# A change to a kernel

A Trainium2 kernel in raw Bass. Each change is traced through the code before it is run; then its result is given, and at the end why.

## The inputs

The reference program's inputs, by name, type and shape:

~~~text
x: float32 [128, 32, 512]
itok_B_78_3631: int32 [128]
itok_B_0_15: int32 [128]
itok_B_2_6: int32 [128]
L0_cond_log_dt: float32 [32]
L0_cond_C: float32 [32, 64, 2]
L0_cond_log_A_real: float32 [32, 64]
L0_cond_A_imag: float32 [32, 64]
L0_cond_D: float32 [32]
L1_cond_weights: float32 [16, 32, 32]
L2_cond_weights: float32 [16, 32, 32]
L3_cond_W_gate: float32 [1376, 512]
L3_cond_W_up: float32 [1376, 512]
L3_cond_W_down: float32 [512, 1376]
L3_cond_A_gate: float32 [1, 16, 16, 512]
L3_cond_B_gate: float32 [1, 16, 1376, 16]
L3_cond_A_up: float32 [1, 16, 16, 512]
L3_cond_B_up: float32 [1, 16, 1376, 16]
L3_cond_A_down: float32 [1, 16, 16, 1376]
L3_cond_B_down: float32 [1, 16, 512, 16]
~~~

## The kernel

This version passes the check below. Parts that the changes do not touch are left out, as marked.

~~~python
import math
from contextlib import ExitStack
import concourse.bass as bass
from concourse import mybir
ALU = mybir.AluOpType
ACT = mybir.ActivationFunctionType
F32 = mybir.dt.float32
F32R = mybir.dt.float32r
I32 = mybir.dt.int32
SP, ACTE = mybir.EngineType.SP, mybir.EngineType.Activation
B, C, T = 128, 32, 512
NS = 64
NCOND = 16
F = 1376
NA, RANK = 16, 16
P = 128
KT = T // P
FT = -(-F // P)
FTAIL = F - (FT - 1) * P
FP = FT * P
UI, UN = 32, T // 32
GB = P // C
NG = 2
BB = NG * GB
TB = BB * C
NBLK = B // BB
WGU = 2 * KT * FP
TN = GB * C
NT = B // GB
PAIRS = ((8, 11), (0, 4), (4, 8))
FW = {q: min(b * P, F) - a * P for q, (a, b) in enumerate(PAIRS)}
NAG = 2 * GB * RANK
KW = 2 * F + NAG
OFF_U = F + NAG
NAD = GB * RANK
DW = NAD + T + NAD
DH = (NAD + T) // 2
WA, WAD, WB, WBD = RANK * 2 * KT, RANK * FT, FT * 2 * P, T
WDJ = ((0, 4), (4, 8), (8, 11))
NW = 2 * KT + len(WDJ)
ROUND = 12582912.0
PIC = 3.1415925
# ... lines 43 to 46 left out
K_ID, K_BLK = 0, 128
K_N = 384
K_T, K_PU, K_PV, K_S = 0, 512, 528, 560
K_PN = 568
NTP = 4
NUW = 6
NWE, NUE, NUF = 6, 10, 14
NW_KF, NW_T, NW_MLP = 4, 40, 30
UCOLS, VCOLS = C * UN, C * UI
X_SB = UCOLS
X_SBH = UCOLS + C
X_V = UCOLS + 2 * C
X_COS = X_V + VCOLS
X_CB = X_COS + UCOLS
X_N = X_CB + C
def cond_resid_kernel(nc, xT, x, lens, idx, ssm, dskip, cst, cstp, w1t, w2, wall, ta, tad, tb, tbd, out):
    kpad = nc.dram_tensor("kpad", (C, P + T), F32, kind="Internal").ap()
    x1p = nc.dram_tensor("x1p", (B * C, T), F32, kind="Internal").ap()
    tm_d = nc.dram_tensor("tm_d", (NCOND, C, 2, C), F32, kind="Internal").ap()
    x1p_bct = x1p.rearrange("(b c) t -> b c t", c=C)
    ctx = ExitStack()
    with ctx:
        def sem(name):
            return ctx.enter_context(nc.semaphore(name))
        def sbin(stack):
            return lambda name, shape, dt=F32: stack.enter_context(nc.sbuf_tensor(name, shape, dt))
        ps = ctx.enter_context(nc.psum_tensor("ps", [P, 8, 512], F32))
        gub = [ps[:, n, :] for n in range(4)]
        atp = ps[:, 4, :]
        misc = ps[:, 5, :]
        acc = [ps[:, 6 + n, 0:DH] for n in range(2)]
# ... lines 78 to 80 left out
        def split_buffers(name, shape):
            hi = sbin(ctx)(name + "_hi", shape, F32R)
            with ExitStack() as raw_only:
                raw = sbin(raw_only)(name + "_raw", shape)
            return hi, raw, sbin(ctx)(name + "_lo", shape, F32R)
# ... lines 86 to 93 left out
        wbd = sb("wbd", [P, 2, 2, P], F32R)
# ... lines 95 to 116 left out
        adraw = sb("adraw", [P, GB * WAD])
        x1_hi, xa, x1_lo = split_buffers("x1", [P, T])
        x1s = [x1_hi, x1_lo]
        xb = sb("xb", [P, T])
        prep = ExitStack()
        sb = sbin(prep)
# ... lines 123 to 130 left out
        zer = sb("zer", [C, P])
        kf = sb("kf", [UN, C, UI])
        prep.close()
        conv = ExitStack()
        sb = sbin(conv)
        tr = sb("tr", [P, NTP, 2, T])
        yo = sb("yo", [P, 2, 2, T])
        ux = sb("ux", [P, C // 2 - 2 * NUW, 2, KT * B])
        conv.close()
        sb = sbin(ctx)
        brs.append(sb("braw1", [P, 4 * 2 * P]))
        bst = sb("bst", [P, 2, 4 * 2 * P], F32R)
        bdst = sb("bdst", [P, T], F32R)
        x3n = sb("x3n", [P, 2, T])
        x3s = [sb("x3_hi", [P, KT, TN], F32R), sb("x3_lo", [P, KT, TN], F32R)]
        x3m = sb("x3m", [P, T])
        act_t = sb("act_t", [P, T])
        ats = [sb("at_hi", [P, T], F32R), sb("at_lo", [P, T], F32R)]
        tm = sb("tm", [P, 2, P])
        ts2 = [sb("t_hi", [P, 2, P], F32R), sb("t_lo", [P, 2, P], F32R)]
        tr2 = sb("tr2", [P, 2, P])
        tdm = sb("tdm", [P, P])
        tdr = sb("tdr", [P, P])
        tds = [sb("td_hi", [P, P], F32R), sb("td_lo", [P, P], F32R)]
        outb = sb("outb", [P, T])
        names = """pk cst cstp small lens w12 zer kf kout wm wms tst tt0 tt1 tt2 tt3 x0
            a1 da dch ph tg kuv kps whi wlo wlv y
            ev yst0 yst1 wz msk
            xin xsum x1hi x1lo wbd x3mm x3n x3t x3hi x3lo
            ag aghi aglo ad adhi adlo b0 b1 bhi blo bd bdhi bdlo
            bfree la tm tmt thi2 tlo2 x3k gu silu mul att atv dn ahi alo td tdm tdt tdhi tdlo accd evac ost""".split() + [
            f"wl{n}" for n in range(NW)] + [f"u{q}" for q in range(C // 2)]
        s = {n: sem("s_" + n) for n in names}
        def at(eng, value):
            return value if isinstance(value, int) else eng.snap(value)
        ident = cs[:, K_ID:K_ID + P]
        tvals = csp[:, K_T:K_T + T]
        def u_pair(q):
            return (ub[:, q] if q < NUW else ua[:, q - NUW] if q < 2 * NUW else ux[:, q - 2 * NUW])
        def load_toeplitz(eng, q):
            src = kpad[2 * q:2 * q + 2, 0:T]
            src = bass.AP(src.tensor, src.offset, [[1, P], [P + T, 2], [1, T]])
            eng.dma_start(tr[:, q % NTP], src).then_inc(s[f"tt{q % NTP}"], 16)
        def load_u(eng, q):
            eng.dma_start(u_pair(q), xT[2 * q:2 * q + 2].rearrange("c p w -> p c w")).then_inc(s[f"u{q}"], 16)
        def entries(engine, i, which, count, lo, hi):
            row = ixs[0:1, bass.ds((i * 2 + which) * BB + lo, hi - lo)]
            _, values = nc.values_load_multi_w_load_instructions(row, engines=(engine,), min_val=0, max_val=count - 1)
            return [bass.ds(v, 1) for v in values]
        pu = csp[:, K_PU:K_PU + UN]
        pv = csp[:, K_PV:K_PV + UI]
        def outer(eng, dst, col, powers, n):
            return eng.tensor_tensor(dst.rearrange("p (h n) -> p h n", n=n),
                                     sm[:, col, :].unsqueeze(2).to_broadcast([P, C, n]),
                                     powers.unsqueeze(1).to_broadcast([P, C, n]), ALU.mult)
        def at_end(n):
            return x3s[n][:].rearrange("p k n -> p (k n)")
        def w_part(gate_up, down, n):
            if n < 2 * KT:
                u, k = n // KT, n % KT
                return gate_up[:, k, u * OFF_U:u * OFF_U + F]
            j0, j1 = WDJ[n - 2 * KT]
            return down[:, j0:j1, NAD:NAD + T]
        def w_hbm(n):
            if n < 2 * KT:
                return wall[:, n * FP:n * FP + F]
            j0, j1 = WDJ[n - 2 * KT]
            return wall[:, WGU + j0 * T:WGU + j1 * T].rearrange("p (j t) -> p j t", t=T)
        def ad_slot(tile, p):
            o = (NAD + T) * p
            return tile[:, :, o:o + NAD]
        def ag_view(tile, u):
            o = F + u * NAD
            return tile[:, :, o:o + NAD].rearrange("p k (b r) -> p k b r", r=RANK)
        def ag_from(u):
            return agraw[:].rearrange("p (b r u k) -> p u k b r", b=GB, u=2, k=KT)[:, u]
        def ad_view(tile, p):
            return ad_slot(tile, p).rearrange("p j (b r) -> p j b r", r=RANK)
        def ad_from():
            return adraw[:].rearrange("p (b r j) -> p j b r", b=GB, j=FT)
        def b_view(p, q):
            n = PAIRS[q][1] - PAIRS[q][0]
            return bst[:, (p + q) % 2, 0:n * 2 * P].rearrange("p (u j f) -> p j u f", u=2, f=P)
        def b_from(p, q):
            n = PAIRS[q][1] - PAIRS[q][0]
            return brs[(p + q) % 2][:, 0:n * 2 * P].rearrange("p (j u f) -> p j u f", u=2, f=P)
        block = ctx.enter_context(nc.Block())
        @block.sync
        def _(sp):
# ... lines 220 to 227 left out
            def load_w(n):
                sp.dma_start(w_part(wg_raw, wd_raw, n), w_hbm(n)).then_inc(s[f"wl{n}"], 16)
# ... lines 230 to 236 left out
            def load_wbd(t, e, p):
                if t is not None:
                    sp.wait_ge(s["x3mm"], t)
                for b in range(GB):
                    p0, p1 = b * C, (b + 1) * C
                    sp.dma_start(wbd[p0:p1, p, :, p0:p1].bitcast(F32), tm_d[e[b]].rearrange("a c l d -> (a c) l d")
                                 ).then_inc(s["wbd"], 16)
            def load_x(t):
                row = at(sp, t * TN)
                sp.wait_ge(s["x3mm"], t)
                sp.dma_start(xa[:], x1p[bass.ds(row, TN), :]).then_inc(s["xin"], 16)
                sp.dma_start(xb[:], x[bass.ds(row, TN), :]).then_inc(s["xin"], 16)
            def load_ag(t, e, first=False):
                if not first:
                    sp.wait_ge(s["aglo"], t)
                for b in range(GB):
                    sp.dma_start(agraw[:, b * WA:(b + 1) * WA], ta[e[b]].rearrange("a p w -> (a p) w")
                                 ).then_inc(s["ag"], 16)
            def load_ad(t, e, first=False):
                if not first:
                    sp.wait_ge(s["adlo"], t)
                for b in range(GB):
                    sp.dma_start(adraw[:, b * WAD:(b + 1) * WAD], tad[e[b]].rearrange("a p w -> (a p) w")
                                 ).then_inc(s["ad"], 16)
            def load_b(t, e, p, q, free=None):
                if free is not None:
                    sp.wait_ge(s["blo"], free)
                    sp.sem_inc(s["bfree"], 1)
                o, w = PAIRS[q][0] * 2 * P, (PAIRS[q][1] - PAIRS[q][0]) * 2 * P
                for b in range(GB):
                    rows = tb[e[b], :, o:o + w].rearrange("a k w -> (a k) w")
                    sp.dma_start(brs[(p + q) % 2][b * 2 * RANK:(b + 1) * 2 * RANK, 0:w],
                                 rows.unsqueeze(1).to_broadcast([RANK, 2, w])).then_inc(s[f"b{(p + q) % 2}"], 16)
            def load_bd(t, e, first=False):
                if not first:
                    sp.wait_ge(s["bdlo"], t)
                for b in range(GB):
                    rows = tbd[e[b]].rearrange("a k w -> (a k) w")
                    sp.dma_start(bdraw[b * 2 * RANK:(b + 1) * 2 * RANK, :],
                                 rows.unsqueeze(1).to_broadcast([RANK, 2, T])).then_inc(s["bd"], 16)
            def store_out(t):
                row = at(sp, t * TN)
                sp.wait_ge(s["evac"], t + 1)
                sp.dma_start(out[bass.ds(row, TN), :], outb[:]).then_inc(s["ost"], 16)
            def mix_data(t, e, p):
                load_x(t)
                load_wbd(t - 1, e, p)
            def tile_io(t, p, here, there, mixes, first=False, last=False):
                if not last:
                    load_ag(t + 1, there)
# ... lines 287 to 294 left out
                if not last:
                    load_b(t + 1, there, 1 - p, 1, t * 3 + 3)
                    load_bd(t + 1, there)
            def block_entries(i, last=False):
                return (entries(SP, i, 0, NA, 0, BB), None if last else entries(SP, i + 1, 0, NA, 0, GB),
                        None if last else entries(SP, i + 1, 1, NCOND, 0, BB))
            def block_io(i, of, first=False, last=False):
                here, there, mixes = of
                tile_io(i * 2, 0, here[0:GB], here[GB:], None if last else mixes[0:GB], first=first)
                tile_io(i * 2 + 1, 1, here[GB:], there, None if last else mixes[GB:], last=last)
# ... lines 305 to 317 left out
            def alongside(q):
# ... lines 319 to 323 left out
                if q == NUW + 1:
                    load_wbd(None, mixes[0:GB], 0)
                    sp.dma_start(xb[:], x[0:TN, :]).then_inc(s["x0"], 16)
                if q == NUW + 2:
                    load_ag(0, here[0:GB], True)
# ... lines 329 to 332 left out
                if q == NUW + 5:
                    load_bd(0, here[0:GB], True)
                    sp.wait_ge(s["wbd"], 16 * GB)
                    load_wbd(None, mixes[GB:], 1)
            def to_tile(c):
                sp.dma_start(xa[c:P:C, :], yo[0:GB, c // 2 % 2, c % 2, :]).then_inc(s["x0"], 16)
            def store_y(q):
                sp.dma_start(x1p_bct[:, 2 * q:2 * q + 2, :], yo[:, q % 2]).then_inc(s[f"yst{q % 2}"], 16)
            for q in range(C // 2 - 2):
                sp.wait_ge(s["ev"], 2 * q + 2)
                store_y(q)
                if q + NTP < C // 2:
                    load_toeplitz(sp, q + NTP)
                alongside(q)
            sp.wait_ge(s["ev"], C - 2)
            store_y(C // 2 - 2)
            to_tile(C - 4)
# ... lines 350 to 352 left out
            for b in range(GB):
                sp.dma_start(xa[b * C:b * C + C - 4, :], x1p[b * C:b * C + C - 4, :]).then_inc(s["x0"], 16)
            sp.wait_ge(s["ev"], C - 1)
            to_tile(C - 2)
            sp.wait_ge(s["ev"], C)
            to_tile(C - 1)
            store_y(C // 2 - 1)
# ... lines 360 to 368 left out
            for n, cols in enumerate((slice(0, DH), slice(DH, T))):
                sp.wait_ge(s["evac"], NT + n)
                sp.dma_start(out[(NT - 1) * TN:NT * TN, cols], outb[:, cols]).then_inc(s["ost"], 16)
            sp.wait_ge(s["ost"], 16 * (NT + 1))
        @block.gpsimd
        def _(pool):
            nc.gpsimd.memset(zer[:], 0.0).then_inc(s["zer"], 1)
            nc.gpsimd.memset(wbd[:].bitcast(F32), 0.0).then_inc(s["wz"], 1)
            def w_low(n):
                pool.wait_ge(s["whi"], n + 1)
                nc.gpsimd.tensor_tensor(w_part(wg_lo, wd_lo, n), w_part(wg_raw, wd_raw, n),
                                        w_part(wg_hi, wd_hi, n).bitcast(F32), ALU.subtract).then_inc(s["wlo"], 1)
            pool.wait_ge(s["kf"], 1)
            for n in (0, 1, 2, 3, 4, 5, 8, 9, 10):
                w_low(n)
            sub = nc.gpsimd.tensor_tensor
            def x_sum(t):
                pool.wait_ge(s["xin"], t * 32)
                sub(xa[:], xa[:], xb[:], ALU.add).then_inc(s["xsum"], 1)
            def x1_low(t):
                pool.wait_ge(s["x1hi"], t + 1)
                sub(x1_lo[:], xa[:], x1_hi[:].bitcast(F32), ALU.subtract).then_inc(s["x1lo"], 1)
            def ag_low(t):
                pool.wait_ge(s["aghi"], t + 1)
                for u in range(2):
                    last = sub(ag_view(wg_lo, u), ag_from(u), ag_view(wg_hi, u).bitcast(F32), ALU.subtract)
                last.then_inc(s["aglo"], 1)
            def ad_low(t, p):
                pool.wait_ge(s["adhi"], t + 1)
                sub(ad_view(wd_lo, p), ad_from(), ad_view(wd_hi, p).bitcast(F32), ALU.subtract).then_inc(s["adlo"], 1)
            def b_low(t, p, q):
                pool.wait_ge(s["bhi"], t * 3 + q + 1)
                v = b_view(p, q)
                sub(v, b_from(p, q), v.bitcast(F32), ALU.subtract).then_inc(s["blo"], 1)
            def bd_low(t):
                pool.wait_ge(s["bdhi"], t + 1)
                sub(bdst[:], bdraw[:], bdst[:].bitcast(F32), ALU.subtract).then_inc(s["bdlo"], 1)
            ag_low(0)
            ad_low(0, 0)
            b_low(0, 0, 0)
            def tile_lows(t, p, last=False):
                if not last:
                    x_sum(t + 1)
                    x1_low(t + 1)
                b_low(t, p, 1)
                if not last:
                    ag_low(t + 1)
                b_low(t, p, 2)
                bd_low(t)
                if not last:
                    ad_low(t + 1, 1 - p)
                    b_low(t + 1, 1 - p, 0)
# ... lines 421 to 426 left out
        def _(act):
            def w_high(chunks):
                for n in chunks:
                    act.wait_ge(s[f"wl{n}"], 16)
                    nc.scalar.activation(w_part(wg_hi, wd_hi, n), w_part(wg_raw, wd_raw, n), ACT.Copy
                                         ).then_inc(s["whi"], 1)
# ... lines 433 to 447 left out
            wm3 = wmp.rearrange("c (s d) -> c s d", d=C)
            nc.scalar.activation(wms[:, :, 0, :].bitcast(F32R), wm3, ACT.Copy).then_inc(s["wms"], 1)
            w_high(range(1, NWE))
            act.wait_ge(s["kf"], 1)
# ... lines 452 to 455 left out
            copy = nc.scalar.activation
            def x1_high(t):
                act.wait_ge(s["xsum"], t + 1)
                copy(x1_hi[:], xa[:], ACT.Copy).then_inc(s["x1hi"], 1)
            def x3_copy(t):
                act.wait_ge(s["x3mm"], t + 1)
                copy(x3m[:], misc, ACT.Copy).then_inc(s["x3n"], 1)
            def x3_keep(t, p, free=None):
                act.wait_ge(s["x3n"], t + 1)
                if free is not None:
                    act.wait_ge(s["evac"], free)
                copy(x3n[:, p, :], x3m[:], ACT.Copy).then_inc(s["x3k"], 1)
            def x3_high(t, free=None):
                act.wait_ge(s["x3t"], t + 1)
                if free is not None:
                    act.wait_ge(s["gu"], free)
                copy(x3s[0][:].rearrange("p k n -> p (k n)"), misc, ACT.Copy).then_inc(s["x3hi"], 1)
            def ag_high(t, first=False):
                act.wait_ge(s["ag"], (t + 1) * 16 * GB)
                if not first:
                    act.wait_ge(s["la"], t)
                for u in range(2):
                    last = copy(ag_view(wg_hi, u), ag_from(u), ACT.Copy)
                last.then_inc(s["aghi"], 1)
            def ad_high(t, p, free=None):
                act.wait_ge(s["ad"], (t + 1) * 16 * GB)
                if free is not None:
                    act.wait_ge(s["td"], free)
                copy(ad_view(wd_hi, p), ad_from(), ACT.Copy).then_inc(s["adhi"], 1)
            def b_high(t, p, q, free=None):
                slot = (p + q) % 2
                act.wait_ge(s[f"b{slot}"], (t * 3 + q - slot) * 8 * GB + 16 * GB)
                if free is not None:
                    act.wait_ge(s["gu"], free)
                copy(b_view(p, q), b_from(p, q), ACT.Copy, scale=odd[:, 0:1]).then_inc(s["bhi"], 1)
            def bd_high(t, first=False):
                act.wait_ge(s["bd"], (t + 1) * 16 * GB)
                if not first:
                    act.wait_ge(s["accd"], t)
                copy(bdst[:], bdraw[:], ACT.Copy, scale=odd[:, 0:1]).then_inc(s["bdhi"], 1)
            def silu(t, p, q):
                w = FW[q]
                act.wait_ge(s["gu"], t * 3 + q + 1)
                copy(act_t[:, 0:w], gub[2 * ((p + q) % 2)][:, 0:w], ACT.Silu).then_inc(s["silu"], 1)
            def a_high(t, q, to=None):
                n = PAIRS[q][1] - PAIRS[q][0]
                if q == 0:
                    act.wait_ge(s["att"], t + 1)
                elif to is not None:
                    act.wait_ge(s["att"], NT + 1)
                else:
                    act.wait_ge(s["dn"], t * 2 + q)
                    act.wait_ge(s["atv"], t * 2 + q)
                copy((ats[0] if to is None else to)[:, 0:n * P], atp[:, 0:n * P], ACT.Copy).then_inc(s["ahi"], 1)
            def t_high(t):
                act.wait_ge(s["tmt"], t + 1)
                copy(ts2[0][:], tr2[:], ACT.Copy).then_inc(s["thi2"], 1)
            def td_high(t):
                act.wait_ge(s["tdt"], t + 1)
                copy(tds[0][:], tdr[:], ACT.Copy).then_inc(s["tdhi"], 1)
            ag_high(0, True)
            ad_high(0, 0)
            act.wait_ge(s["msk"], 1)
            nc.scalar.activation(silu1[:], odd[:], ACT.Silu)
            x1_high(0)
            act.wait_ge(s["y"], C)
            act.wait_ge(s["yst0"], 16 * C // 4)
            act.wait_ge(s["yst1"], 16 * C // 4)
            b_high(0, 0, 0)
            x3_copy(0)
            x3_high(0)
            x3_keep(0, 0)
            def tile_act(t, p, first=False, last=False):
                if not first:
                    silu(t - 1, 1 - p, 2)
                if not last:
                    x1_high(t + 1)
                if not first:
                    a_high(t - 1, 2)
                t_high(t)
                if not last:
                    x3_copy(t + 1)
                b_high(t, p, 1, None if first else t * 3)
                silu(t, p, 0)
                if not last:
                    ag_high(t + 1)
                a_high(t, 0)
                if not first:
                    td_high(t - 1)
                b_high(t, p, 2, t * 3 + 1)
                silu(t, p, 1)
                bd_high(t, first)
                if not last:
                    x3_keep(t + 1, 1 - p, None if first else t)
                    ad_high(t + 1, 1 - p, None if first else t)
                    b_high(t + 1, 1 - p, 0, t * 3 + 2)
                a_high(t, 1)
                if not last:
                    x3_high(t + 1, t * 3 + 3)
            tile_act(0, 0, first=True)
            tile_act(1, 1)
            with act.Fori(1, NBLK - 1) as i:
                tile_act(i * 2, 0)
                tile_act(i * 2 + 1, 1)
            tile_act(NT - 2, 0)
            tile_act(NT - 1, 1, last=True)
            silu(NT - 1, 1, 2)
            a_high(NT - 1, 2, at_end(0))
            td_high(NT - 1)
        @block.vector
        def _(dve):
            chain = [0]
            def link(ins):
                chain[0] += 1
                ins.then_inc(s["dch"], 1)
                dve.wait_ge(s["dch"], chain[0])
            V = nc.vector
            def w_low(n):
                dve.wait_ge(s["whi"], n + 1)
                V.tensor_tensor(w_part(wg_lo, wd_lo, n), w_part(wg_raw, wd_raw, n),
                                w_part(wg_hi, wd_hi, n).bitcast(F32), ALU.subtract).then_inc(s["wlv"], 1)
            def v(n):
                return sm[:, n, :]
            DT, EA, A_, BI, TH = 0, 1, 2, 3, 4
            aim, cr, ci = pk[:, 2, :], pk[:, 3, :], pk[:, 4, :]
            dve.wait_ge(s["pk"], 16)
            ek, er, eq, e0 = sm[:, 5:7, :], sm[:, 7:9, :], sm[:, 9:11, :], sm[:, 11:13, :]
            link(V.tensor_scalar(e0, pk[:, 0:2, :], 87.0, -87.0, ALU.min, ALU.max))
            link(V.tensor_scalar(ek, e0, 1.0 / math.log(2.0), ROUND, ALU.mult, ALU.add))
            link(V.tensor_scalar(ek, ek, -ROUND, None, ALU.add))
            link(V.scalar_tensor_tensor(out=er, in0=ek, scalar=-L1, in1=e0, op0=ALU.mult, op1=ALU.add))
# ... lines 587 to 625 left out
            def pair(n):
                return sm[:, n:n + 2, :]
            def twice(a):
                return a.unsqueeze(1).to_broadcast([P, 2, C])
# ... lines 630 to 670 left out
            V.tensor_tensor(wms[:, :, 1, :].bitcast(F32R), wmp.rearrange("c (s d) -> c s d", d=C),
                            wms[:, :, 0, :], ALU.subtract).then_inc(s["wms"], 1)
            for n in range(2):
                dve.wait_ge(s["kps"], n + 1)
# ... lines 675 to 678 left out
            d0 = kf[0:1, :, 0:1].rearrange("i h j -> i (h j)")
            V.tensor_tensor(d0, d0, dsk[:], ALU.add).then_inc(s["kf"], 1)
            link(V.tensor_scalar(atp[:, 2 * P:3 * P], ident, 0.0, None, ALU.mult))
            link(V.tensor_reduce(odd[:], ident.rearrange("p (n e) -> p n e", e=2)[:, :, 1:2], mybir.AxisListType.XY, ALU.add))
# ... lines 683 to 686 left out
            for h in range(C):
# ... lines 688 to 691 left out
                if q >= 2:
                    dve.wait_ge(s[f"yst{q % 2}"], 16 * (q // 2))
                V.tensor_tensor(yo[:, q % 2, h % 2, :], yp[h % 4], mk[:], ALU.mult).then_inc(s["ev"], 1)
            tt = V.tensor_tensor
            def x3_low(t):
                dve.wait_ge(s["x3hi"], t + 1)
                tt(x3s[1][:].rearrange("p k n -> p (k n)"), misc, x3s[0][:].rearrange("p k n -> p (k n)").bitcast(F32),
                   ALU.subtract).then_inc(s["x3lo"], 1)
            def turn(to, of, blocks):
                for i, j in blocks:
                    rows, cols = slice(i * C, (i + 1) * C), slice(j * C, (j + 1) * C)
                    last = V.transpose(to[cols].rearrange("f (k n) -> f k n", n=P)[:, :, rows],
                                       of[rows].rearrange("n (k f) -> n k f", f=P)[:, :, cols])
                return last
            GRID = [(i, j) for i in range(GB) for j in range(GB)]
            def x3_turn(t, part, done=False):
                dve.wait_ge(s["x3n"], t + 1)
                last = turn(misc, x3m[:], part)
                if done:
                    last.then_inc(s["x3t"], 1)
            def a_turn(t, q):
                dve.wait_ge(s["mul"], t * 3 + q + 1)
                turn(atp, act_t[:], GRID).then_inc(s["atv"], 1)
            def t_mask(t, p):
                dve.wait_ge(s["la"], t + 1)
                dup = [2, NAD, 2]
                tt(tm[:].rearrange("p u (n e) -> p u n e", e=2),
                   gub[2 * (p % 2)][:, FW[0]:FW[0] + NAG].rearrange("p (u n) -> p u n", u=2).unsqueeze(3).to_broadcast([P] + dup),
                   mask[:].unsqueeze(1).unsqueeze(3).to_broadcast([P] + dup), ALU.mult).then_inc(s["tm"], 1)
            def t_turn(t):
                dve.wait_ge(s["tm"], t + 1)
                V.transpose(tr2[:].rearrange("p u n -> p (u n)"), tm[:].rearrange("p u n -> p (u n)")
                            ).then_inc(s["tmt"], 1)
            def td_turn(t):
                dve.wait_ge(s["tdm"], t + 1)
                V.transpose(tdr[:], tdm[:]).then_inc(s["tdt"], 1)
            def t_low(t):
                dve.wait_ge(s["thi2"], t + 1)
                tt(ts2[1][:], tr2[:], ts2[0][:].bitcast(F32), ALU.subtract).then_inc(s["tlo2"], 1)
            def act_mul(t, p, q):
                w = FW[q]
                dve.wait_ge(s["silu"], t * 3 + q + 1)
                tt(act_t[:, 0:w], act_t[:, 0:w], gub[2 * ((p + q) % 2) + 1][:, 0:w], ALU.mult).then_inc(s["mul"], 1)
            def a_low(t, q, to=None):
                n = PAIRS[q][1] - PAIRS[q][0]
                hi, lo = to or ats
                dve.wait_ge(s["ahi"], t * 3 + q + 1)
                tt(lo[:, 0:n * P], atp[:, 0:n * P], hi[:, 0:n * P].bitcast(F32), ALU.subtract
                   ).then_inc(s["alo"], 1)
            def td_mask(t, p):
                dve.wait_ge(s["td"], t + 1)
                cols = acc[0][:, 0:NAD] if p == 0 else acc[1][:, DH - NAD:DH]
                dup = [NAD, 2]
                tt(tdm[:].rearrange("p (n e) -> p n e", e=2), cols.unsqueeze(2).to_broadcast([P] + dup),
                   mask[:].unsqueeze(2).to_broadcast([P] + dup), ALU.mult).then_inc(s["tdm"], 1)
            def td_low(t):
                dve.wait_ge(s["tdhi"], t + 1)
                tt(tds[1][:], tdr[:], tds[0][:].bitcast(F32), ALU.subtract).then_inc(s["tdlo"], 1)
            def out_sum(t, p, stored=None):
                dve.wait_ge(s["accd"], t + 1)
                dve.wait_ge(s["x3k"], t + 1)
                if stored is not None:
                    dve.wait_ge(s["ost"], stored)
                cut = DH - NAD if p == 0 else DH
                left = acc[0][:, NAD:DH] if p == 0 else acc[0]
                right = acc[1] if p == 0 else acc[1][:, 0:DH - NAD]
                tt(outb[:, 0:cut], left, x3n[:, p, 0:cut], ALU.add)
                tt(outb[:, cut:T], right, x3n[:, p, cut:T], ALU.add).then_inc(s["evac"], 1)
            dve.wait_ge(s["x0"], 16 * (5 + GB))
            tt(xa[:], xa[:], xb[:], ALU.add).then_inc(s["xsum"], 1)
            dve.wait_ge(s["x1hi"], 1)
            tt(x1_lo[:], xa[:], x1_hi[:].bitcast(F32), ALU.subtract).then_inc(s["x1lo"], 1)
            x3_low(0)
            def tile_dve(t, p, first=False, second=False, last=False):
                if not first:
                    act_mul(t - 1, 1 - p, 2)
                    a_turn(t - 1, 2)
                t_mask(t, p)
                t_turn(t)
                if not first:
                    a_low(t - 1, 2)
                t_low(t)
                if not last:
                    x3_turn(t + 1, GRID[0:8])
                act_mul(t, p, 0)
                if not last:
                    x3_turn(t + 1, GRID[8:16], True)
                if not first:
                    td_mask(t - 1, 1 - p)
                    td_turn(t - 1)
                a_low(t, 0)
                if not first:
                    td_low(t - 1)
                    out_sum(t - 1, 1 - p, None if second else (t - 1) * 16)
                act_mul(t, p, 1)
                a_turn(t, 1)
                a_low(t, 1)
                if not last:
                    x3_low(t + 1)
            tile_dve(0, 0, first=True)
            tile_dve(1, 1, second=True)
            with dve.Fori(1, NBLK - 1) as i:
                tile_dve(i * 2, 0)
                tile_dve(i * 2 + 1, 1)
            tile_dve(NT - 2, 0)
            tile_dve(NT - 1, 1, last=True)
            act_mul(NT - 1, 1, 2)
            a_low(NT - 1, 2, (at_end(0), at_end(1)))
            td_mask(NT - 1, 1)
            td_turn(NT - 1)
            td_low(NT - 1)
            dve.wait_ge(s["x3k"], NT)
            dve.wait_ge(s["ost"], (NT - 1) * 16)
            for n, (bank, cols) in enumerate(((acc[0], slice(0, DH)), (acc[1][:, 0:DH - NAD], slice(DH, T)))):
                dve.wait_ge(s["accd"], NT + n)
                tt(outb[:, cols], bank, x3n[:, 1, cols], ALU.add).then_inc(s["evac"], 1)
        @block.tensor
        def _(pe):
            mm = nc.tensor.matmul
            pe.wait_ge(s["w12"], 32)
            pe.wait_ge(s["cst"], 16)
            idc = cs[0:C, K_ID:K_ID + C]
            for c in range(NCOND):
                o = wmp[:, c * C:(c + 1) * C]
                mm(o, w1s[:, c, :], w2s[:, c, :], start=True, stop=False)
                mm(o, w1s[:, c, :], idc, start=False, stop=False)
                mm(o, idc, w2s[:, c, :], start=False, stop=False)
                last = mm(o, idc, idc, start=False, stop=True)
            last.then_inc(s["wm"], 1)
            pe.wait_ge(s["kuv"], 1)
            for h in range(C):
                n, o = h // (C // 2), h % (C // 2) * UI
                last = mm(kp[n][:, o:o + UI], kk[:, h * UN:(h + 1) * UN],
                          xs[:, X_V + h * UI:X_V + (h + 1) * UI], start=True, stop=True)
                if (h + 1) % (C // 2) == 0:
                    last.then_inc(s["kps"], 1)
            PASSES = ((0, 0), (0, 1), (1, 0))
            def keep_warm(bank, n):
                for _ in range(n):
                    mm(bank[:, 0:2 * P], wg_hi[:, 0, 0:P], wg_hi[:, 0, 0:2 * P], start=True, stop=True)
            pe.wait_ge(s["whi"], 1)
            pe.wait_ge(s["wms"], 2)
            keep_warm(misc, NW_KF)
            pe.wait_ge(s["kf"], 1)
            keep_warm(misc, NW_T)
            for h in range(C):
                q = h // 2
                if h % 2 == 0:
                    pe.wait_ge(s[f"u{q}"], 16)
                    pe.wait_ge(s[f"tt{q % NTP}"], 16 * (q // NTP) + 16)
                if h >= 4:
                    pe.wait_ge(s["ev"], h - 3)
                for c in range(KT):
                    last = mm(yp[h % 4][:, c * P:T], u_pair(q)[:, h % 2, c * P:(c + 1) * P],
                              tr[:, q % NTP, h % 2, 0:T - c * P], start=(c == 0), stop=(c == KT - 1))
                last.then_inc(s["y"], 1)
            wgs = [wg_hi, wg_lo]
            wds = [wd_hi, wd_lo]
            def mix(t, p):
                pe.wait_ge(s["x1hi"], t + 1)
                pe.wait_ge(s["wbd"], (t + 1) * 16 * GB)
                mm(misc, wbd[:, p, 0, :], x1_hi[:], start=True, stop=False)
                mm(misc, wbd[:, p, 1, :], x1_hi[:], start=False, stop=False)
                pe.wait_ge(s["x1lo"], t + 1)
                mm(misc, wbd[:, p, 0, :], x1_lo[:], start=False, stop=True).then_inc(s["x3mm"], 1)
            def chunk(p, q, u):
                bank = gub[2 * ((p + q) % 2) + u]
                w = FW[q]
                o = u * OFF_U + PAIRS[q][0] * P
                n = w + NAG if (q == 0 and u == 0) else w
                for k in range(KT):
                    for a, b in PASSES:
                        last = mm(bank[:, 0:n], x3s[a][:, k, :], wgs[b][:, k, o:o + n],
                                  start=(k == 0 and a + b == 0), stop=False, skip_group_check=True)
                return last
            def lora_b(t, p, q):
                pe.wait_ge(s["blo"], t * 3 + q + 1)
                w = FW[q]
                n = (PAIRS[q][1] - PAIRS[q][0]) * P
                for u in range(2):
                    for a in range(2):
                        last = mm(gub[2 * ((p + q) % 2) + u][:, 0:w], ts2[a][:, u, :],
                                  bst[:, (p + q) % 2, u * n:u * n + w], start=False, stop=(a == 1),
                                  skip_group_check=True)
                last.then_inc(s["gu"], 1)
            def a_turn(t, q):
                pe.wait_ge(s["mul"], t * 3 + q + 1)
                j0, j1 = PAIRS[q]
                for j in range(j0, j1):
                    m = P if j < FT - 1 else FTAIL
                    o = (j - j0) * P
                    last = nc.tensor.transpose(atp[0:m, o:o + P], act_t[:, o:o + m], ident)
                last.then_inc(s["att"], 1)
            def down(t, p, q, blocks=None):
                pe.wait_ge(s["alo"], t * 3 + q + 1)
                j0, j1 = PAIRS[q]
                for j in range(j0, j1) if blocks is None else blocks:
                    m = P if j < FT - 1 else FTAIL
                    for a, b in PASSES:
                        for h in range(2):
                            o = NAD * p + h * DH
                            last = mm(acc[h], ats[a][0:m, (j - j0) * P:(j - j0 + 1) * P], wds[b][0:m, j, o:o + DH],
                                      start=(q == 0 and j == j0 and a + b == 0), stop=False, skip_group_check=True)
                if blocks is None:
                    last.then_inc(s["td" if q == 2 else "dn"], 1)
            def down_half(h, blocks):
                j0 = PAIRS[2][0]
                o = NAD + h * DH
                for j in blocks:
                    for a, b in PASSES:
                        last = mm(acc[h], at_end(a)[:, (j - j0) * P:(j - j0 + 1) * P], wds[b][:, j, o:o + DH],
                                  start=False, stop=False, skip_group_check=True)
                return last
            def lora_b_down(t, p):
                pe.wait_ge(s["tdlo"], t + 1)
                pe.wait_ge(s["bdlo"], t + 1)
                cut = DH - NAD if p == 0 else DH
                left = acc[0][:, NAD:DH] if p == 0 else acc[0]
                right = acc[1] if p == 0 else acc[1][:, 0:DH - NAD]
                for a in range(2):
                    mm(left, tds[a][:], bdst[:, 0:cut], start=False, stop=(a == 1), skip_group_check=True)
                    last = mm(right, tds[a][:], bdst[:, cut:T], start=False, stop=(a == 1), skip_group_check=True)
                last.then_inc(s["accd"], 1)
            keep_warm(atp, NW_MLP)
            mix(0, 0)
            keep_warm(atp, 6)
            pe.wait_ge(s["x3n"], 1)
            for k in range(KT):
                last = nc.tensor.transpose(misc[:, k * P:(k + 1) * P], x3m[:, k * P:(k + 1) * P], ident)
            last.then_inc(s["x3t"], 1)
            keep_warm(atp, 12)
            pe.wait_ge(s["ev"], C)
            pe.wait_ge(s["wlo"], 6)
            pe.wait_ge(s["wlv"], 2)
            def tile_pe(t, p, first=False, last=False):
                pe.wait_ge(s["x3lo"], t + 1)
                pe.wait_ge(s["aglo"], t + 1)
                chunk(p, 0, 0).then_inc(s["la"], 1)
                chunk(p, 0, 1)
                if not last:
                    mix(t + 1, 1 - p)
                if not first:
                    pe.wait_ge(s["mul"], t * 3)
                chunk(p, 1, 0)
                pe.wait_ge(s["tlo2"], t + 1)
                lora_b(t, p, 0)
                if not first:
                    down(t - 1, 1 - p, 2)
                a_turn(t, 0)
                chunk(p, 1, 1)
                if not first:
                    lora_b_down(t - 1, 1 - p)
                lora_b(t, p, 1)
                chunk(p, 2, 0)
                if not first:
                    pe.wait_ge(s["evac"], t)
                else:
                    pe.wait_ge(s["wlo"], 9)
                pe.wait_ge(s["adlo"], t + 1)
                down(t, p, 0)
                chunk(p, 2, 1)
                lora_b(t, p, 2)
                if not last:
                    down(t, p, 1)
            tile_pe(0, 0, first=True)
            tile_pe(1, 1)
            with pe.Fori(1, NBLK - 1) as i:
                tile_pe(i * 2, 0)
                tile_pe(i * 2 + 1, 1)
            tile_pe(NT - 2, 0)
            tile_pe(NT - 1, 1, last=True)
            j0, j1 = PAIRS[1]
            down(NT - 1, 1, 1, range(j0, j0 + 2))
            a_turn(NT - 1, 2)
            down(NT - 1, 1, 1, range(j0 + 2, j1))
            pe.wait_ge(s["alo"], NT * 3)
            j0, j1 = PAIRS[2]
            down_half(1, range(j0, j1)).then_inc(s["td"], 1)
            down_half(0, range(j0, j0 + 2))
            down_half(0, range(j0 + 2, j1))
            pe.wait_ge(s["tdlo"], NT)
            pe.wait_ge(s["bdlo"], NT)
            for bank, cols in ((acc[0], slice(0, DH)), (acc[1][:, 0:DH - NAD], slice(DH, T))):
                for a in range(2):
                    last = mm(bank, tds[a][:], bdst[:, cols], start=False, stop=(a == 1), skip_group_check=True)
                last.then_inc(s["accd"], 1)
def kernel(**inputs):
    import numpy as np
# ... lines 980 to 983 left out
    x = g["x"]
    xT = x.transpose(1, 2, 0).reshape(C, KT, P, B)[:, :, ::-1].transpose(0, 2, 1, 3).reshape(C, P, KT * B)
    def twice(a):
        return np.concatenate([a.T, a.T], axis=0)
# ... lines 988 to 1003 left out
    def hidden(w):
        o = np.zeros((P, KT, FP), np.float32)
        o[:, :, :F] = w.T.reshape(KT, P, F).transpose(1, 0, 2)
        return o.reshape(P, KT * FP)
# ... lines 1008 to 1031 left out
    for name, a in arrays.items():
        a = np.ascontiguousarray(a)
        feeds["in_" + name] = a
        args.append(nc.dram_tensor("in_" + name, a.shape, mb.dt.from_np(a.dtype), kind="ExternalInput").ap())
    args.append(nc.dram_tensor("out_x", (B * C, T), mb.dt.from_np(np.dtype("float32")), kind="ExternalOutput").ap())
# ... lines 1037 to 1040 left out
~~~

## The check

Each version is built for the chip and then run in the instruction-level simulator with its race detector on. The run must end, and the outputs must be finite and agree with the reference within bounds. A version can fail by a data race, a semaphore race, a deadlock, NaN or inf, wrong values, a read of memory that it has not written, or a refusal by the build. The simulator fills memory that was never written with NaN and refuses most reads of bytes that still belong to an earlier tile.

## Change 1, to the kernel above

~~~diff
--- before.py
+++ after.py
@@ -158,11 +158,14 @@
             ev yst0 yst1 wz msk
             xin xsum x1hi x1lo wbd x3mm x3n x3t x3hi x3lo
             ag aghi aglo ad adhi adlo b0 b1 bhi blo bd bdhi bdlo
-            bfree la tm tmt thi2 tlo2 x3k gu silu mul att atv dn ahi alo td tdm tdt tdhi tdlo accd evac ost""".split() + [
+            fsum fhi flo fmm fcp ft fxh fxl bfree la tm tmt thi2 tlo2 x3k gu silu mul att atv dn ahi alo td tdm tdt tdhi tdlo accd evac ost""".split() + [
             f"wl{n}" for n in range(NW)] + [f"u{q}" for q in range(C // 2)]
         s = {n: sem("s_" + n) for n in names}
         def at(eng, value):
             return value if isinstance(value, int) else eng.snap(value)
+        HALF = (slice(0, T // 2), slice(T // 2, T))
+        def half_done(n, first_half, whole):
+            return s[first_half if n == 0 else whole]
         ident = cs[:, K_ID:K_ID + P]
         tvals = csp[:, K_T:K_T + T]
         def u_pair(q):
@@ -517,13 +520,20 @@
             ad_high(0, 0)
             act.wait_ge(s["msk"], 1)
             nc.scalar.activation(silu1[:], odd[:], ACT.Silu)
-            x1_high(0)
+            for n, h in enumerate(HALF):
+                act.wait_ge(half_done(n, "fsum", "xsum"), 1)
+                copy(x1_hi[:, h], xa[:, h], ACT.Copy).then_inc(half_done(n, "fhi", "x1hi"), 1)
             act.wait_ge(s["y"], C)
             act.wait_ge(s["yst0"], 16 * C // 4)
             act.wait_ge(s["yst1"], 16 * C // 4)
+            x3h = x3s[0][:].rearrange("p k n -> p (k n)")
+            for n, h in enumerate(HALF):
+                act.wait_ge(half_done(n, "fmm", "x3mm"), 1)
+                copy(x3m[:, h], misc[:, h], ACT.Copy).then_inc(half_done(n, "fcp", "x3n"), 1)
+            for n, h in enumerate(HALF):
+                act.wait_ge(half_done(n, "ft", "x3t"), 1)
+                copy(x3h[:, h], misc[:, h], ACT.Copy).then_inc(half_done(n, "fxh", "x3hi"), 1)
             b_high(0, 0, 0)
-            x3_copy(0)
-            x3_high(0)
             x3_keep(0, 0)
             def tile_act(t, p, first=False, last=False):
                 if not first:
@@ -758,10 +768,16 @@
                 tt(outb[:, 0:cut], left, x3n[:, p, 0:cut], ALU.add)
                 tt(outb[:, cut:T], right, x3n[:, p, cut:T], ALU.add).then_inc(s["evac"], 1)
             dve.wait_ge(s["x0"], 16 * (5 + GB))
-            tt(xa[:], xa[:], xb[:], ALU.add).then_inc(s["xsum"], 1)
-            dve.wait_ge(s["x1hi"], 1)
-            tt(x1_lo[:], xa[:], x1_hi[:].bitcast(F32), ALU.subtract).then_inc(s["x1lo"], 1)
-            x3_low(0)
+            for n, h in enumerate(HALF):
+                tt(xa[:, h], xa[:, h], xb[:, h], ALU.add).then_inc(half_done(n, "fsum", "xsum"), 1)
+            for n, h in enumerate(HALF):
+                dve.wait_ge(half_done(n, "fhi", "x1hi"), 1)
+                tt(x1_lo[:, h], xa[:, h], x1_hi[:, h].bitcast(F32), ALU.subtract
+                   ).then_inc(half_done(n, "flo", "x1lo"), 1)
+            x3h, x3l = [x3s[a][:].rearrange("p k n -> p (k n)") for a in range(2)]
+            for n, h in enumerate(HALF):
+                dve.wait_ge(half_done(n, "fxh", "x3hi"), 1)
+                tt(x3l[:, h], misc[:, h], x3h[:, h].bitcast(F32), ALU.subtract).then_inc(half_done(n, "fxl", "x3lo"), 1)
             def tile_dve(t, p, first=False, second=False, last=False):
                 if not first:
                     act_mul(t - 1, 1 - p, 2)
@@ -854,12 +870,12 @@
                 mm(misc, wbd[:, p, 1, :], x1_hi[:], start=False, stop=False)
                 pe.wait_ge(s["x1lo"], t + 1)
                 mm(misc, wbd[:, p, 0, :], x1_lo[:], start=False, stop=True).then_inc(s["x3mm"], 1)
-            def chunk(p, q, u):
+            def chunk(p, q, u, ks=range(KT)):
                 bank = gub[2 * ((p + q) % 2) + u]
                 w = FW[q]
                 o = u * OFF_U + PAIRS[q][0] * P
                 n = w + NAG if (q == 0 and u == 0) else w
-                for k in range(KT):
+                for k in ks:
                     for a, b in PASSES:
                         last = mm(bank[:, 0:n], x3s[a][:, k, :], wgs[b][:, k, o:o + n],
                                   start=(k == 0 and a + b == 0), stop=False, skip_group_check=True)
@@ -913,20 +929,33 @@
                     last = mm(right, tds[a][:], bdst[:, cut:T], start=False, stop=(a == 1), skip_group_check=True)
                 last.then_inc(s["accd"], 1)
             keep_warm(atp, NW_MLP)
-            mix(0, 0)
-            keep_warm(atp, 6)
-            pe.wait_ge(s["x3n"], 1)
-            for k in range(KT):
-                last = nc.tensor.transpose(misc[:, k * P:(k + 1) * P], x3m[:, k * P:(k + 1) * P], ident)
-            last.then_inc(s["x3t"], 1)
-            keep_warm(atp, 12)
+            pe.wait_ge(s["wbd"], 16 * GB)
+            for n, h in enumerate(HALF):
+                pe.wait_ge(half_done(n, "fhi", "x1hi"), 1)
+                mm(misc[:, h], wbd[:, 0, 0, :], x1_hi[:, h], start=(n == 0), stop=False, skip_group_check=True)
+                mm(misc[:, h], wbd[:, 0, 1, :], x1_hi[:, h], start=False, stop=False, skip_group_check=True)
+                pe.wait_ge(half_done(n, "flo", "x1lo"), 1)
+                mm(misc[:, h], wbd[:, 0, 0, :], x1_lo[:, h], start=False, stop=True, skip_group_check=True
+                   ).then_inc(half_done(n, "fmm", "x3mm"), 1)
+            for n in range(2):
+                pe.wait_ge(half_done(n, "fcp", "x3n"), 1)
+                for k in range(2 * n, 2 * n + 2):
+                    last = nc.tensor.transpose(misc[:, k * P:(k + 1) * P], x3m[:, k * P:(k + 1) * P], ident)
+                last.then_inc(half_done(n, "ft", "x3t"), 1)
+            keep_warm(atp, 8)
             pe.wait_ge(s["ev"], C)
             pe.wait_ge(s["wlo"], 6)
             pe.wait_ge(s["wlv"], 2)
             def tile_pe(t, p, first=False, last=False):
-                pe.wait_ge(s["x3lo"], t + 1)
                 pe.wait_ge(s["aglo"], t + 1)
-                chunk(p, 0, 0).then_inc(s["la"], 1)
+                if first:
+                    pe.wait_ge(s["fxl"], 1)
+                    chunk(p, 0, 0, range(0, KT // 2))
+                    pe.wait_ge(s["x3lo"], 1)
+                    chunk(p, 0, 0, range(KT // 2, KT)).then_inc(s["la"], 1)
+                else:
+                    pe.wait_ge(s["x3lo"], t + 1)
+                    chunk(p, 0, 0).then_inc(s["la"], 1)
                 chunk(p, 0, 1)
                 if not last:
                     mix(t + 1, 1 - p)
~~~

### Trace

1. The hunks, in diff order.
 - Names: eight semaphores added (`fsum fhi flo fmm fcp ft fxh fxl`); `HALF` gives columns 0:256 and 256:512; `half_done` picks the new semaphore for n=0 and the old one for n=1.
 - ACT prologue: `x1_high(0)`, `x3_copy(0)`, `x3_high(0)` become half-width copies over `x1_hi`, `xa`, `x3m`, `misc`, `x3s[0]`; `b_high(0,0,0)` moves behind them.
 - DVE prologue: half-width sum, `x1_lo` and `x3s[1]`.
 - PE `chunk`: takes a range `ks`.
 - PE prologue: `mix(0, 0)` is written out by halves into `misc`; transposes go by halves; `keep_warm(atp, 6)` is removed and `keep_warm(atp, 12)` becomes 8.
 - `tile_pe`: the first tile's `chunk(p,0,0)` is split between `fxl` and `x3lo`.

2. Semaphore count. The printed list holds 79 names, plus NW = 8+3 = 11 `wl`, plus 16 `u`, which is 106 before and 114 after. The Trainium skill's overview gives 256 per core, of which some are reserved; these names likely fit. Each new semaphore has one increment and is waited for at 1. Each old one (`xsum x1hi x1lo x3mm x3n x3t x3hi x3lo`) still rises by exactly 1 for tile 0, on its second half. Later waits at t+1 are therefore unshifted.

3. Do the SBUF halves have their orders? DVE adds `xa[:, h]` and increments `fsum`, then `xsum`. ACT waits and copies to `x1_hi[:, h]`, raising `fhi`, then `x1hi`. DVE waits for those before the `x1_lo[:, h]` subtraction, so its reading of its own `xa` sum is ordered through ACT. PE's half-0 matmuls wait `fhi` and `flo`, and its half-1 matmuls wait `x1hi` and `x1lo`. Every operand half is written first. `wait_ge(s["wbd"], 16 * GB)` = 64 matches what `mix(0, 0)` asked for at t=0.

4. Does half 1 accumulate correctly with `start=(n == 0)`? The three half-0 matmuls start with start=True, which clears the has_written bits of the whole 2 KiB bank on all four quadrants. Half 1 then begins with start=False on columns 256:512, where the bits are clear, so it overwrites; the next two add. A second start would have been harmless to finished half-0 data anyway. The values are right.

5. Do the split chunks read what exists? `x3s` is [P, 4, 128] flattened to 512, so columns 0:256 are k=0,1 and 256:512 are k=2,3. `range(0, 2)` follows `fxl`, which DVE raises after waiting for ACT's `fxh`; thus both `x3s[0]` and `x3s[1]` hold k=0,1. `range(2, 4)` follows `x3lo`. The start flag stays on k=0 with a+b=0 only. `la` is raised once. This closes.

6. Now the bank. `misc = ps[:, 5, :]` is one [P, 512] fp32 slice, 2048 bytes, exactly bank 5 on all 128 partitions. Both halves lie in the same bank and all four quadrants. Question: can PE and ACT be in that bank together?
 - PE: the third matmul of half 0 raises `fmm`; next come `pe.wait_ge(x1hi, 1)` and three matmuls writing `misc[:, 256:512]`.
 - ACT: `act.wait_ge(half_done(0, "fmm", ...), 1)` and then reads `misc[:, 0:256]`.
 After `fmm` = 1, PE's half-1 matmuls depend only on `x1hi` and `x1lo`, raised from ACT's earlier copy and from DVE. Neither depends on ACT's `misc` read, and ACT's read does not wait for `x3mm`. The two are unordered. ACT's waits for `y`, `yst0` and `yst1` before it could delay the read on some schedule, so this overlap alone is possible rather than certain.

7. The next pair does not depend on that delay. ACT finishes `x3m[:, 0:256]` and raises `fcp` = 1, then, on `x3mm` = 1, copies `misc[:, 256:512]`. PE, on `fcp` = 1, transposes k=0,1 into `misc[:, 0:256]`. PE issued both mix halves earlier in its stream, so if ACT was late, `x3mm` is already 1 and ACT's half-1 read starts right behind half 0, while the PE transposes start from the same event. Nothing orders this PE write with that ACT read. If ACT was early, step 6's pair overlaps instead.

8. The third pair: the transposes for k=0,1 raise `ft`; ACT then reads `misc[:, 0:256]` into `x3h`. PE waits for `x3n` and writes columns 256:512. ACT's `x3h` half-0 read comes after its own `x3n` increment, with no order against PE's second two transposes. Also, DVE on `fxh` reads `misc[:, 0:256]` while ACT, on `x3t`, reads `misc[:, 256:512]`: two readers in one bank.

9. Do disjoint columns excuse this? The PSUM page of the Trainium skill says any two of the three engines in one bank and quadrant at once raise a collision even for disjoint columns, reads against reads included, and that the hardware neither stalls nor arbitrates. Colliding reads mostly return wrong data. The columns do not help.

10. Does the printed code elsewhere order by bank? In the replaced lines, `x3_copy(0)` waited for `x3mm` from the last matmul of the whole bank; the transposes waited for `x3n` after the whole copy; `x3_high` waited for `x3t` after the last transpose; `x3_low` waited for `x3hi`. Each engine had bank 5 alone. The tail splits by `acc[0]` and `acc[1]`, which are banks 6 and 7, so its halves are really different banks. The new split is different in kind: it cuts inside one bank.

11. Remaining places. `b_high(0,0,0)` raises `bhi` later, but `b_low` in Pool and `lora_b` only wait; none of the earlier prologue lines waits for `blo`. `mix(1, 1)` into `misc` follows `x3lo` = 1 on PE, so the DVE and ACT reads are over. `x1_high(1)` waits for `xsum` = 2, and `load_x(1)` waits for `x3mm` = 1, after all tile-0 readers of `x1_hi` and `xa` on PE; `x1lo` was waited for before that last matmul. `x3_keep(0, 0)` waits for `x3n` = 1, raised after both copies. No cycle appears: each half's chain DVE, ACT, DVE, PE, ACT, PE, ACT, DVE runs forwards.

12. Weighing. Arithmetic, counts, progress and SBUF orders hold. The fault is bank 5 shared by PE and ACT (and ACT with DVE) with no semaphore between their halves, at the first mix, at the transposes and at the `x3h` copies. At least one overlap is to be expected on any schedule. The forecast is a PSUM bank conflict reported as a data race, met before any output is compared.

Verdict before the run: it fails with a data race (chance of passing: 8 in 100).

### Result

The version failed with a data race.

~~~text
PsumBankConflict: PSUM bank conflict (core 0): Activation READ(ps) and the earlier PE WRITE(ps) both use PSUM bank 5, partitions 0-31, and nothing orders them: the earlier instruction is PE instruction #304 and engine Activation is only synchronized with PE instructions through #301.
Prior Instruction I-3365 :  PE Matmult wait:S[s_x1lo]>=1 out=[dt.float32@ps_set+2816:[[4096, 128], [1, 256]]] in=[dt.float32r@x1_lo_set+256:[[512, 128], [1, 256]], dt.float32r@wbd_set:[[512, 128], [1, 128]]] start_tensor_calc=False stop_tensor_calc=True tile_size=(128, 128) tile_position=(0, 0)  update:S[s_x3mm]++1
Current Instruction I-1896 : ACT Activation wait:S[s_fmm]>=1 out=[dt.float32@x3m_set:[[512, 128], [1, 256]]] in=[dt.float32@ps_set+2560:[[4096, 128], [1, 256]], 0, 1, 0] func=ActivationFunctionType.Copy  update:S[s_fcp]++1
~~~

## Trying a fix

Step 6 found it: #301 raises `s_fmm`, which orders the read at `ps_set+2560`; #304 is half 1's third matmul, at +2816, also in bank 5. Steps 7 and 8 give the same slip. A separate bank for half 1 mends all three without extra waits.

~~~diff
--- before.py
+++ after.py
@@ -165,4 +165,5 @@
             return value if isinstance(value, int) else eng.snap(value)
         HALF = (slice(0, T // 2), slice(T // 2, T))
+        half_bank = (misc[:, 0:T // 2], acc[1][:, 0:T // 2])
         def half_done(n, first_half, whole):
             return s[first_half if n == 0 else whole]
@@ -530,8 +531,8 @@
             for n, h in enumerate(HALF):
                 act.wait_ge(half_done(n, "fmm", "x3mm"), 1)
-                copy(x3m[:, h], misc[:, h], ACT.Copy).then_inc(half_done(n, "fcp", "x3n"), 1)
+                copy(x3m[:, h], half_bank[n], ACT.Copy).then_inc(half_done(n, "fcp", "x3n"), 1)
             for n, h in enumerate(HALF):
                 act.wait_ge(half_done(n, "ft", "x3t"), 1)
-                copy(x3h[:, h], misc[:, h], ACT.Copy).then_inc(half_done(n, "fxh", "x3hi"), 1)
+                copy(x3h[:, h], half_bank[n], ACT.Copy).then_inc(half_done(n, "fxh", "x3hi"), 1)
             b_high(0, 0, 0)
             x3_keep(0, 0)
@@ -778,5 +779,5 @@
             for n, h in enumerate(HALF):
                 dve.wait_ge(half_done(n, "fxh", "x3hi"), 1)
-                tt(x3l[:, h], misc[:, h], x3h[:, h].bitcast(F32), ALU.subtract).then_inc(half_done(n, "fxl", "x3lo"), 1)
+                tt(x3l[:, h], half_bank[n], x3h[:, h].bitcast(F32), ALU.subtract).then_inc(half_done(n, "fxl", "x3lo"), 1)
             def tile_dve(t, p, first=False, second=False, last=False):
                 if not first:
@@ -933,13 +934,14 @@
             for n, h in enumerate(HALF):
                 pe.wait_ge(half_done(n, "fhi", "x1hi"), 1)
-                mm(misc[:, h], wbd[:, 0, 0, :], x1_hi[:, h], start=(n == 0), stop=False, skip_group_check=True)
-                mm(misc[:, h], wbd[:, 0, 1, :], x1_hi[:, h], start=False, stop=False, skip_group_check=True)
+                mm(half_bank[n], wbd[:, 0, 0, :], x1_hi[:, h], start=True, stop=False, skip_group_check=True)
+                mm(half_bank[n], wbd[:, 0, 1, :], x1_hi[:, h], start=False, stop=False, skip_group_check=True)
                 pe.wait_ge(half_done(n, "flo", "x1lo"), 1)
-                mm(misc[:, h], wbd[:, 0, 0, :], x1_lo[:, h], start=False, stop=True, skip_group_check=True
+                mm(half_bank[n], wbd[:, 0, 0, :], x1_lo[:, h], start=False, stop=True, skip_group_check=True
                    ).then_inc(half_done(n, "fmm", "x3mm"), 1)
             for n in range(2):
                 pe.wait_ge(half_done(n, "fcp", "x3n"), 1)
                 for k in range(2 * n, 2 * n + 2):
-                    last = nc.tensor.transpose(misc[:, k * P:(k + 1) * P], x3m[:, k * P:(k + 1) * P], ident)
+                    o = (k - 2 * n) * P
+                    last = nc.tensor.transpose(half_bank[n][:, o:o + P], x3m[:, k * P:(k + 1) * P], ident)
                 last.then_inc(half_done(n, "ft", "x3t"), 1)
             keep_warm(atp, 8)
~~~

Half 0 keeps bank 5 and half 1 takes bank 7, whose 288 columns hold 256. Within each bank the existing semaphores order every handover, and both mixes start with a cleared bank. `down(0, 0, 0)` overwrites `acc[1]` only after `x3lo`. The remaining risk is a left-out early use of bank 7; the waits for `kf`, `wms` and `fhi` likely cover it. A pass is likely. Chance of passing: 88 in 100.

The patched version passed the check.

The pass confirms that with half 1 in bank 7 the check finds no unordered pair in one bank. The pair of step 6 is still unordered, but its two accesses now lie in different banks. The patched version was not run on a chip. It cures the fault, adds no wait and keeps every split. The forecast's "bank 7, whose 288 columns" is wrong: those are the columns of `acc[1]`; the bank has 512. That earlier users of bank 7 are finished was a guess at left-out lines, which the pass supports. No hunk was tested alone.

## Why change 1 failed

The deciding rule comes from the PSUM page of the Trainium skill: two engines in one bank and quadrant must be ordered even at disjoint columns. Before the change, `x3_copy(0)` waited for `x3mm`, raised by the last matmul of the bank.

A chip could be harmed too: the page says an overlap raises `PSUM_COLLISION` and mostly corrupts the read. Whether these accesses would overlap in time there is not run.

The trace in hindsight. The forecast was right, by the reported cause. Step 6 decided it and names the exact pair; steps 9 and 10 give the rule and the lost protection.

Step 11 is loose in "tile-0 readers of `x1_hi` and `xa` on PE": PE reads `x1_hi`, `x1_lo` and `wbd`; `xa` is read by ACT and DVE. Its conclusion holds.

Step 2's counts hold: 79 + 11 + 16 = 106, then 114. Step 12's expected overlap "on any schedule" is not run; the message shows missing order, not timing.

The further pairs in steps 7 and 8 follow from the printed waits, but no message reported them. In the patched version each pair falls in different banks. Step 4's `start=(n == 0)` was not judged by a run that ended: the patched version starts each half with `start=True` in its own bank.

To carry over. When a whole-tile handoff through PSUM is split into column halves with their own semaphores, check which bank each half lies in: halves in one bank and on the same quadrants still need every cross-engine pair ordered, disjoint columns or not.
